# A change to a kernel

A Trainium2 kernel in raw Bass. Each change is traced through the code before it is run; then its result is given, and at the end why.

## The inputs

From the reference program:

~~~python
kernel_name = 'mk_xattn_ffn_d2_seqx_r8_188b6d'
~~~

The reference program's inputs, by name, type and shape:

~~~text
x: float32 [4, 256, 256]
itok_BxS_13_99985: int32 [4, 256]
ctx_2048: float32 [4, 256, 256]
L0_ffn_Wq: float32 [256, 256]
L0_ffn_Wk: float32 [256, 256]
L0_ffn_Wv: float32 [256, 256]
L0_ffn_Wo: float32 [256, 256]
L0_ffn_w_ln1: float32 [256]
L0_ffn_w_ln2: float32 [256]
L0_ffn_Wr: float32 [8, 256]
L0_ffn_Wg: float32 [8, 512, 256]
L0_ffn_Wu: float32 [8, 512, 256]
L0_ffn_Wd: float32 [8, 256, 512]
L1_xattn_w: float32 [256]
L1_xattn_u: float32 [256]
L1_ffn_w1: float32 [1024, 256]
L1_ffn_w2: float32 [256, 1024]
~~~

## The kernel

This version passes the check below. Parts that the changes do not touch are left out, as marked.

~~~python
import concourse.bass as bass
from concourse import mybir
from contextlib import ExitStack
def mixed_block_kernel(nc, x, ids, ctx_t, wqkv_t, wo_t, wr_t, wexp, ln1, ln2, ln2_col, decay, decay_row, bonus, w1_t, w2_t, out):
    F = mybir.dt.float32
    R = mybir.dt.float32r
    BF = mybir.dt.bfloat16
    I32 = mybir.dt.int32
    U32 = mybir.dt.uint32
    ALU = mybir.AluOpType
    ACT = mybir.ActivationFunctionType
    AX = mybir.AxisListType.X
    P = 128
    D = 256
    KC = D // P
    N = x.shape[0]
    NT = N // P
    B = 4
    S = N // B
    TB = S // P
# ... lines 21 to 23 left out
    NE = wexp.shape[0]
# ... lines 25 to 27 left out
    NSLOT = (2 * N + NE * (P - 1)) // P
    NSE = NSLOT + NSLOT % 2
    F1 = w1_t.shape[2]
    FC = F1 // P
    EPS = 1e-5
# ... lines 33 to 35 left out
    with ctx:
# ... lines 37 to 41 left out
        x_sb = sb(base, "x_sb", [P, NT, D])
        res = sb(base, "res", [P, NT, D])
# ... lines 44 to 51 left out
        ident = sb(base, "ident", [P, P])
        ident_b = sb(base, "ident_b", [P, P], BF)
        earlier = sb(base, "earlier", [P, P], BF)
# ... lines 55 to 72 left out
        w_row = sb(base, "w_row", [KC, P])
        t_row = sb(base, "t_row", [KC, KC, S])
# ... lines 75 to 80 left out
        neghalf = sb(base, "neghalf", [P, 2])
        stat6 = sb(base, "stat6", [P, 2, 6])
        mv = sb(base, "mv", [P, 5, NT, 2])
        rs = sb(base, "rs", [P, 5, NT])
        rs_tmp = sb(base, "rs_tmp", [P, 5, NT, 3])
# ... lines 86 to 123 left out
        hc = sb(base, "hc", [P, 2, D])
        RING = 3
        scope_p = ExitStack()
        ring_hi = sb(scope_p, "ring_hi", [P, RING * WE - H // 2 * S])
        q_pack2 = sb(scope_p, "q_pack2", [P, H // 2, S], R)
        ring_lo = sb(scope_p, "ring_lo", [P, RING * WE - H // 2 * S])
# ... lines 130 to 132 left out
        we_hi = sb(scope_w, "we_hi", [P, RING * WE], R)
        we_lo = sb(scope_w, "we_lo", [P, RING * WE], R)
# ... lines 135 to 177 left out
        xg = sb(scope_m, "xg", [P, NSLOT, D])
# ... lines 179 to 209 left out
        bank = [ctx.enter_context(nc.psum_tensor(f"bank{i}", [P, 512], F)) for i in range(8)]
# ... lines 211 to 219 left out
        in_expert = [sem(f"in_expert{i}") for i in range(RING)]
        split_u = sem("split_u")
        split_d = sem("split_d")
        in_rest = [sem(f"in_rest{i}") for i in range(RING)]
# ... lines 224 to 226 left out
        stats_in = [sem(f"stats_in{i}") for i in range(5)]
        rstd_in = [sem(f"rstd_in{i}") for i in range(5)]
# ... lines 229 to 279 left out
        c_x = sem("c_x")
# ... lines 281 to 284 left out
        last_res = sem("last_res")
# ... lines 286 to 288 left out
        w_ready = sem("w_ready")
# ... lines 290 to 305 left out
        c_h = sem("c_h")
        c_tr = sem("c_tr")
# ... lines 308 to 332 left out
        NP = B * H // 2
        HP = H // 2
        HH = HP // 2
        MAX_ROW = 4 * HD - 1
        LEAD = 8
        FRONT = 6
        NM_AT = {max(2, HH * g - 3): g for g in range(1, 2 * B)}
        P_AT = {4: 6, 6: 7}
# ... lines 341 to 347 stand in the diff
        LAST_OUT = 3
# ... lines 349 to 355 stand in the diff
            first, end = ((min(i + LEAD + 1, FRONT + 2 * (i + 1)) if i >= 0 else FRONT) for i in (max(m, 0) - 1, m))
            return range(first, min(end, NP))
        def row_banks(r):
            return bank[0:2] if r < TWO_BANKS and r % 2 == 0 else bank[2:4]
        def row_bank_free(r):
            return 2 * (r - 1) if r < TWO_BANKS else 2 * r
        def where(n):
            return n // H, n % H
        def ep_batch(m, at):
            b, hp = m // HP, m % HP
            return b - 1 if b >= 1 and hp == at else None
        def quad_at(m):
# ... lines 368 to 374 stand in the diff
                                        pos_sf[:, 1, c, :].unsqueeze(2).to_broadcast([P, NT, P]), ALU.is_equal)
        def max_bank(g):
            return bank[5] if g == 0 else bank[EP_Z]
        def out_of(i):
            if i < NT - TB:
                return bank[(EP_X, EP_Y)[i % TB]][:, 0:D]
            return bank[(EP_X, LAST_OUT)[i % TB]][:, 0:D]
        def logits_of(i):
            if i < NT - TB:
                return bank[(EP_X, EP_Y)[i % TB]][:, D:D + NE]
            return bank[EP_Y][:, i % TB * NE:(i % TB + 1) * NE]
        def values_of(b):
            return ctx_sb[:, :, b * S:(b + 1) * S]
# ... lines 388 to 393 stand in the diff
        def _(sp):
            xv = x.rearrange("(i p) d -> p i d", p=P)
            sp.dma_start(x_sb[:, 0:2, :], xv[:, 0:2, :]).then_inc(in_x[0], 16)
            for c in range(2):
                sp.dma_start(ctx_sb[:, :, ctx_half(c)], ctx_t.rearrange("(k p) e f -> p k (e f)", p=P)[:, :, ctx_half(c)])\
                    .then_inc(in_ctx[c], 16)
            sp.dma_start(ids_sb[:, :], ids).then_inc(in_ids, 16)
            for u, tiles in ((1, slice(2, 4)), (2, slice(4, NT))):
                sp.dma_start(x_sb[:, tiles, :], xv[:, tiles, :]).then_inc(in_x[u], 16)
            for dst, src in ((ln1_sb, ln1), (ln2_row, ln2.to_broadcast([P, D])), (ln2_sb, ln2_col), (decay_sb, decay), (w_row, decay_row), (bonus_sb, bonus)):
                sp.dma_start(dst[:, :], src).then_inc(in_small, 16)
# ... lines 405 to 407 left out
            def load_expert(e):
                r = e % RING
# ... lines 410 to 412 left out
            for e in range(RING - 1):
# ... lines 414 to 456 left out
            load_expert(RING - 1)
# ... lines 458 to 470 left out
            for e in range(RING, NE):
                done = sp.value_load(incl_i[0:1, e - RING:e - RING + 1], min_val=0, max_val=NSLOT)
                sp.wait_ge(m_y, done + 1)
                load_expert(e)
            sp.wait_ge(w_ready, W_DONE)
            sp.wait_ge(y_out, 16 * NSLOT)
# ... lines 477 to 487 left out
        def _(pool):
            g = nc.gpsimd
            chain = [0]
            def link(ins):
                chain[0] += 1
                ins.then_inc(pool_chain, 1)
                pool.wait_ge(pool_chain, chain[0])
            def rsqrt(kind, i):
                pool.wait_ge(stats_in[kind], i + 1)
                link(g.tensor_scalar(rs_tmp[:, kind, i, 0:1], mv[:, kind, i, 1:2], EPS, 1.0, ALU.add, ALU.mult))
                return g.tensor_tensor(rs[:, kind, i:i + 1], rs_tmp[:, kind, i, 0:1], neghalf[:, 0:1], ALU.pow)
            link(g.memset(neghalf[:, :], -0.5))
            link(g.memset(ident[:, :], 0.0))
            g.affine_select(out=ident[:, :], in_=ident[:, :], compare_op=ALU.not_equal, fill=1.0,
                            base=0, pattern=[[-1, P]], channel_multiplier=1).then_inc(consts, 1)
            for i in range(2):
                rsqrt(0, i).then_inc(rstd_in[0], 1)
# ... lines 505 to 516 left out
            for i in range(2, NT):
                rsqrt(0, i).then_inc(rstd_in[0], 1)
# ... lines 519 to 537 left out
            for i in range(NT):
                pool.wait_ge(a_y_in, i + 1)
                link(g.tensor_tensor(x_sb[:, i, :], x_sb[:, i, :], a_y[:, i % 2, 0, :], ALU.add))
                g.tensor_tensor(x_sb[:, i, :], x_sb[:, i, :], a_y[:, i % 2, 1, :], ALU.add).then_inc(a_x, 1)
# ... lines 542 to 544 left out
                pool.wait_ge(stats_in[1], i + 1)
                g.tensor_scalar(rs_tmp[:, 1, i, 0:1], mv[:, 1, i, 1:2], EPS, 1.0, ALU.add, ALU.mult)
                link(g.tensor_scalar(rs_tmp[:, 1, i, 1:2], mv[:, 1, i, 1:2], 1.0 + EPS, EPS * EPS, ALU.mult, ALU.add))
                g.tensor_tensor(rs_b[:, i, :], rs_tmp[:, 1, i, 0:2], neghalf[:, :], ALU.pow).then_inc(rstd_in[1], 1)
# ... lines 549 to 567 left out
            link(g.iota(t_row[:, :, :], pattern=[[0, KC], [1, S]], base=0, channel_multiplier=0,
                        allow_small_or_imprecise_dtypes=True))
            g.affine_select(out=t_row[:, :, :], in_=t_row[:, :, :], compare_op=ALU.not_equal, fill=0.0,
                            base=-1, pattern=[[1, KC], [0, S]], channel_multiplier=1).then_inc(consts, 1)
            def split_piece(e, j):
                r = e % RING
                if j == 0:
                    pool.wait_ge(in_expert[r], 16 * (e // RING + 1))
                if j == 4:
                    pool.wait_ge(in_rest[r], 16 * (e // RING + 1))
                piece = slice(r * WE + j * WE // W_PIECES, r * WE + (j + 1) * WE // W_PIECES)
                link(g.tensor_scalar(we_hi[:, piece], we_lo[:, piece].bitcast(F), 1.0, 0.0, ALU.mult, ALU.add))
                last = g.tensor_tensor(we_lo[:, piece], we_lo[:, piece].bitcast(F), we_hi[:, piece].bitcast(F),
                                       ALU.subtract)
                if j == 3:
                    last.then_inc(split_u, 1)
                if j == 5:
                    last.then_inc(split_d, 1)
            def split_expert(e):
                for j in range(W_PIECES):
                    split_piece(e, j)
            split_expert(0)
            for m in range(NP + HP):
                bt = ep_batch(m, EP_WO)
                if bt is not None:
                    tiles = slice(bt * TB, (bt + 1) * TB)
                    pool.wait_ge(stats_in[2], TB * (bt + 1))
                    link(g.tensor_scalar(rs_tmp[:, 2, tiles, 1], rs_tmp[:, 2, tiles, 1], EPS, 1.0, ALU.add, ALU.mult))
                    g.tensor_tensor(rs[:, 2, tiles], rs_tmp[:, 2, tiles, 1], neghalf[:, :], ALU.pow).then_inc(rstd_in[2], 1)
                    if bt + 1 < RING:
                        split_expert(bt + 1)
            pool.wait_ge(route_in, ROUTE_TOK)
            for u in range(2):
                pool.wait_ge(xn_out[u], 16 * (NT // 2))
            pool.wait_ge(stats_in[2], NT)
            pool.wait_ge(last_res, TB)
# ... lines 604 to 615 stand in the diff
                g.indirect_dma_start(y_dram, bass.IndirectOffsetOnAxis(y_row[:, s:s + 1], 0), xg[:, s, :], None)\
                    .then_inc(y_out, 16)
            def c_scale(i):
                last = rsqrt(3, i)
                link(last)
                last = g.tensor_scalar(rs_tmp[:, 3, i, 1:2], mv[:, 3, i, 0:1], rs[:, 3, i:i + 1], -1.0,
                                       ALU.mult, ALU.mult)
                last.then_inc(rstd_in[3], 1)
            def c_times_v(b):
# ... lines 625 to 628 left out
                    pool.wait_ge(c_ytr, TB * (b - 1))
                g.tensor_tensor(e_v[:, b % 2, :, :], e, values_of(b), ALU.mult).then_inc(c_ev, 1)
            def d_round_h(i):
                pool.wait_ge(d_inv_h, i + 1)
                h = q_h[:, i % H_BUF, :]
                g.tensor_tensor(q_deq[:, i, 0:1], q_unit[:, i, 0:1], wmean[:, 0:1], ALU.mult).then_inc(d_deq_h, 1)
                g.tensor_scalar(h, h, q_inv[:, i, 0:1], MAGIC, ALU.mult, ALU.add).then_inc(d_hr, 1)
            def d_round_g(i):
                pool.wait_ge(d_inv_g, i + 1)
# ... lines 638 to 644 stand in the diff
                if i == 5:
                    c_times_v(1)
            c_times_v(2)
            for i in range(2):
                rsqrt(4, i).then_inc(rstd_in[4], 1)
            c_times_v(3)
            for i in range(2, 5):
                rsqrt(4, i).then_inc(rstd_in[4], 1)
            for i in range(H_AHEAD):
                d_round_h(i)
                rsqrt(4, i + 5).then_inc(rstd_in[4], 1)
# ... lines 656 to 660 left out
        def _(act):
            a = nc.scalar
            a.preload_act_table(ACT.Silu)
            def ctx_high(c):
                act.wait_ge(in_ctx[c], 16)
                a.activation(ctx_hi[:, :, ctx_half(c)], ctx_sb[:, :, ctx_half(c)], ACT.Copy).then_inc(ctx_hi_in, 1)
            def a_first(i):
# ... lines 668 to 670 left out
                a.activation(a_hi[:, i % 2, :, :].rearrange("p k n -> p (k n)"), bank[4][:, 0:D],
                             ACT.Copy).then_inc(a_hi_in, 1)
            def a_share(i):
# ... lines 674 to 676 left out
                a.activation(a_u[:, i % 2, :], bank[0][:, 0:D], ACT.Copy, scale=emask[:, 0, i:i + 1]).then_inc(a_u0, 1)
            def a_shares2(i):
# ... lines 679 to 681 left out
                for e in range(2):
                    last = a.activation(a_y[:, i % 2, e, :], bank[2][:, e * D:(e + 1) * D], ACT.Copy,
                                        scale=emask[:, e, i:i + 1])
                last.then_inc(a_y01, 1)
            def b_turned(i):
                act.wait_ge(b_tr, i + 1)
                a.activation(h_t[:, :, i * P:(i + 1) * P], bank[6][:, 0:D].rearrange("p (k n) -> p k n", k=KC),
                             ACT.Copy).then_inc(b_ht, 1)
            def b_high(m):
# ... lines 691 to 694 left out
                a.activation(qk_parts[:, qk, 0, :, :], bank[7][:, :].rearrange("p (k n) -> p k n", k=KC),
                             ACT.Copy, scale=(HD ** -0.5 if qk == 0 else 1.0)).then_inc(b_hi, 1)
# ... lines 697 to 702 left out
            for i in range(NT):
# ... lines 704 to 710 left out
                a.activation(a_acthi[:, i % 2, :, :].rearrange("p k n -> p (k n)"), bank[5][:, 0:D],
                             ACT.Copy).then_inc(a_hi2_in, 1)
# ... lines 713 to 719 left out
                if i == 1:
                    act.wait_ge(wo_mm, WO_TURNED)
                    a.activation(wo_turned, bank[7][:, :], ACT.Copy).then_inc(wo_in, 1)
                if i == 3:
                    act.wait_ge(wo_mm, WO_JOINED)
                    a.activation(wc, bank[7][:, 0:KC * NE].rearrange("p (k e) -> p k e", k=KC), ACT.Copy).then_inc(wo_in, 1)
            b_high(4)
            def v_copy(b):
# ... lines 728 to 732 left out
                for t, src in enumerate(bank[4:6] if b == 0 else bank[EP_X:EP_Y + 1]):
                    a.activation(v_aug[:, b % 2, t, :, 0:HD], src[:, 0:D].rearrange("p (h d) -> p h d", h=H), ACT.Copy)
                    last = a.activation(logit[:, b * TB + t, :], src[:, D:D + NE], ACT.Copy)
                last.then_inc(b_vaug, 1)
            def nm_copy(g):
# ... lines 738 to 740 left out
                a.activation(negmax_t[:, g % 2, :], max_bank(g)[0:H // 2, 0:S], ACT.Copy, scale=-1.0).then_inc(nm_row, 1)
# ... lines 742 to 746 left out
            for m in range(NP + HP):
# ... lines 748 to 763 left out
                if gidx is not None:
# ... lines 765 to 767 left out
                    a.activation(o_t[:, gidx % 4, :], bank[6][:, 0:S], ACT.Copy).then_inc(o_copied, 1)
            for i in (NT - 2, NT - 1):
                act.wait_ge(ep_wo, i + 1)
                a.activation(h_tok[:, i % TB, :], out_of(i), ACT.Square, scale=D ** -0.5, accum_out=rs_tmp[:, 2, i, 1:2])\
                    .then_inc(stats_in[2], 1)
            for i in (NT - 2, NT - 1):
                act.wait_ge(ep_xn, i + 1)
                a.activation(res[:, i, :], out_of(i), ACT.Copy).then_inc(last_res, 1)
# ... lines 776 to 778 left out
            def m_xhigh(s):
# ... lines 780 to 782 left out
                a.activation(xg_hi[:, s % 2, :, :].rearrange("p k n -> p (k n)"), bank[0][:, 0:D],
                             ACT.Copy).then_inc(m_xhi, 1)
# ... lines 785 to 787 left out
            def m_ahigh(s):
                act.wait_ge(m_at, s + 1)
                a.activation(act_hi[:, s % 2, :, :].rearrange("p k n -> p (k n)"), bank[5][:, :],
                             ACT.Copy).then_inc(m_ahi, 1)
            def m_result(s):
                act.wait_ge(m_y, s + 2)
                a.activation(xg[:, s, :], bank[6 + s % 2][:, 0:D], ACT.Copy).then_inc(m_yc, 1)
# ... lines 795 to 797 left out
            for s in range(NSLOT):
                if s + 1 < NSLOT:
                    m_silu(s + 1)
                m_ahigh(s)
                if s + 2 < NSLOT:
# ... lines 803 to 806 left out
            a.activation(p_st[:, :, :, 0:1], ctx_sb[:, :, :].rearrange("p k (b t) -> p b k t", b=B)[:, :, :, 0:1],
                         ACT.Copy, scale=Q_FIRST).then_inc(c_first, 1)
            a.activation(q_st[:, :, :, 0:1], ctx_sb[:, :, :].rearrange("p k (b t) -> p b k t", b=B)[:, :, :, 0:1],
                         ACT.Copy, scale=0.0, bias=Q_FIRST).then_inc(c_first, 1)
            def c_exp(b):
                act.wait_ge(c_tr, TB * (b + 1))
                if b >= 2:
                    act.wait_ge(c_ytr, TB * (b - 1))
                for k in range(KC):
                    last = a.activation(e_now[:, b % 2, k, :], keys_of(b)[:, k, :], ACT.Exp, bias=e_bias[:, k:k + 1])
# ... lines 817 to 819 left out
                a.activation(bank[EXP_BANK[b]][:, :], bank[KEY_BANK[b]][:, :], ACT.Exp).then_inc(c_f, 1)
            def c_divide(i):
                act.wait_ge(c_ytr, i + 1)
                if i >= 2:
                    act.wait_ge(stats_in[4], i - 1)
                a.activation(c_rec[:, i % 2, :], bank[i % 2][:, D:2 * D], ACT.Ln).then_inc(c_ln, 1)
                act.wait_ge(c_ln, i + 1)
                a.activation(c_rec[:, i % 2, :], c_rec[:, i % 2, :], ACT.Exp, scale=-1.0).then_inc(c_guess, 1)
# ... lines 828 to 855 stand in the diff
                c_norm(i)
            c_exp(2)
            for i in range(2, 4):
                c_divide(i)
            c_exp(3)
            for i in range(4, NT):
                c_divide(i)
            a.preload_act_table(ACT.Gelu)
            def d_h_copy(i):
# ... lines 865 to 867 left out
                a.activation(q_ht[:, i % 2, :, :].rearrange("p k n -> p (k n)"), bank[6][:, 0:D],
                             ACT.Copy, bias=-MAGIC).then_inc(d_htc, 1)
# ... lines 870 to 877 left out
            def d_g_copy(i):
# ... lines 879 to 881 left out
                for c in range(2):
                    last = a.activation(q_gt[:, i % 2, 4 * c:4 * c + 4, :].rearrange("p k n -> p (k n)"),
                                        bank[4 + c][:, :], ACT.Copy, bias=-MAGIC)
# ... lines 885 to 894 left out
        def _(dve):
            v = nc.vector
            chain = [0]
            def link(ins):
                chain[0] += 1
                ins.then_inc(dve_chain, 1)
                dve.wait_ge(dve_chain, chain[0])
            def stats(kind, i, src):
                link(v.bn_stats(stat6[:, i % 2, :], src))
                v.bn_aggr(mv[:, kind, i, :], stat6[:, i % 2, :]).then_inc(stats_in[kind], 1)
            def normalise(dst, kind, i, src, factor=None):
                return v.tensor_scalar(dst, src, mv[:, kind, i, 0:1],
                                       rs[:, kind, i:i + 1] if factor is None else factor,
                                       ALU.subtract, ALU.mult)
            def a_norm(i):
                dve.wait_ge(rstd_in[0], i + 1)
                if i >= 2:
                    dve.wait_ge(a_tr, i - 1)
                normalise(a_h[:, i % 2, :], 0, i, x_sb[:, i, :]).then_inc(a_h_in, 1)
            dve.wait_ge(in_x[0], 16)
            for i in range(2):
                stats(0, i, x_sb[:, i, :])
# ... lines 917 to 922 left out
            def expert_masks():
# ... lines 924 to 928 left out
                v.tensor_scalar(emask[:, 0, :], ge[:, 0, :], -1.0, 1.0, ALU.mult, ALU.add)
# ... lines 930 to 932 left out
            def decay_terms():
                dve.wait_ge(in_small, 96)
                v.tensor_scalar(w_neg[:, :], decay_sb[:, :], 0.0, None, ALU.min)
                v.scalar_tensor_tensor(e_bias[:, :], decay_sb[:, :], 0.0, bonus_sb[:, :], ALU.max, ALU.add)
                v.tensor_scalar(w_row[:, :], w_row[:, :], -1.0, 0.0, ALU.mult, ALU.min).then_inc(wkv_row, 1)
# ... lines 938 to 942 left out
            def a_select(i):
# ... lines 944 to 946 left out
                for e in range(1, NE_A):
                    last = v.scalar_tensor_tensor(u, bank[e // 2][:, (e % 2) * D:(e % 2 + 1) * D],
                                                  emask[:, e, i:i + 1], u, ALU.mult, ALU.add)
# ... lines 950 to 963 left out
            def a_others(i):
                dve.wait_ge(a_down, 2 * (i + 1))
                dve.wait_ge(a_y01, i + 1)
                for e in range(2):
                    y = a_y[:, i % 2, e, :]
                    last = v.scalar_tensor_tensor(y, bank[3][:, e * D:(e + 1) * D], emask[:, 2 + e, i:i + 1], y,
                                                  ALU.mult, ALU.add)
                last.then_inc(a_y_in, 1)
            def b_stats(i):
                dve.wait_ge(a_x, i + 1)
                stats(1, i, x_sb[:, i, :])
            def b_norm(i):
                dve.wait_ge(rstd_in[1], i + 1)
                normalise(res[:, i, :], 1, i, x_sb[:, i, :], rs_b[:, i, 0:1])
                if i >= 2:
                    dve.wait_ge(b_tr, i - 1)
                normalise(xn_b[:, i % 2, :], 1, i, x_sb[:, i, :], rs_b[:, i, 1:2]).then_inc(b_xn, 1)
# ... lines 981 to 987 left out
            def weight_total(n):
# ... lines 989 to 991 left out
                last = v.tensor_reduce(wabs[:, half, j:j + 1], raw, AX, ALU.add, apply_absolute_value=True)
                if n == 3:
                    last.then_inc(w_ready, 1)
            def weight_scales():
                dve.wait_ge(w_tot, 1)
                link(v.tensor_scalar(wmean[:, :], bank[0][:, D:D + 2], 1.0 / (F1 * D), EPS, ALU.mult, ALU.max))
                v.reciprocal(wscale[:, :], wmean[:, :]).then_inc(w_ready, 1)
            def quantise(step):
# ... lines 1000 to 1002 left out
                dst = (w1q, w2q)[j][:, :, :].rearrange("p k n -> p (k n)")[:, cols]
                if step == 0:
                    dve.wait_ge(w_ready, W_SCALED)
                    dve.wait_ge(consts, 3)
                const = magic[:, pass_no % 2:pass_no % 2 + 1].to_broadcast([P, W_HALF])
                if pass_no == 0:
                    last = v.scalar_tensor_tensor(raw, raw, wscale[:, j:j + 1], const, ALU.mult, ALU.add)
                elif pass_no == 1:
                    last = v.scalar_tensor_tensor(raw, raw, MAGIC + 1.0, const, ALU.min, ALU.max)
                else:
                    last = v.tensor_tensor(dst, raw, const, ALU.subtract)
                if step == 11:
                    last.then_inc(w_ready, 1)
                elif half == 1 and pass_no < 2:
                    link(last)
            def row_max(m):
# ... lines 1019 to 1022 left out
                for t in range(TB):
                    keys = (t + 1) * P
                    last = v.tensor_tensor_reduce(
                        out=junk[:, m % 4, t * P:t * P + keys], in0=row_banks(m // 2)[h % 2][:, t * P:t * P + keys],
                        in1=causal[:, 2 * P - keys:2 * P], scale=1.0, scalar=-3e38, op0=ALU.add, op1=ALU.max,
# ... lines 1028 to 1038 left out
            for i in range(2, 4):
                stats(0, i, x_sb[:, i, :])
# ... lines 1041 to 1043 left out
            for i in range(4, NT):
                stats(0, i, x_sb[:, i, :])
# ... lines 1046 to 1072 left out
            dve.wait_ge(rstd_in[1], NT)
# ... lines 1074 to 1089 left out
            def ep_add(tiles):
                dve.wait_ge(ep_wo, tiles[-1] + 1)
                for i in tiles:
                    last = v.tensor_tensor(res[:, i, :], out_of(i), res[:, i, :], ALU.add)
                link(last)
                for i in tiles:
                    last = v.bn_stats(stat6[:, i % 2, :], res[:, i, :])
                link(last)
                for i in tiles:
                    last = v.bn_aggr(mv[:, 2, i, :], stat6[:, i % 2, :])
                link(last)
                for i in tiles:
                    v.scalar_tensor_tensor(rs_tmp[:, 2, i, 1:2], mv[:, 2, i, 0:1], mv[:, 2, i, 0:1], mv[:, 2, i, 1:2],
                                           ALU.mult, ALU.add).then_inc(stats_in[2], 1)
            def ep_rms(bt):
                dve.wait_ge(rstd_in[2], bt + 1)
                for i in range(bt * TB, (bt + 1) * TB):
                    if bt >= 1:
                        dve.wait_ge(xn_out[i % 2], 16 * bt)
                    v.scalar_tensor_tensor(x2_n[:, i % 2, :], res[:, i, :] if bt < B - 1 else out_of(i), rs[:, 2, i:i + 1], ln2_row[:, :],
                                           ALU.mult, ALU.mult).then_inc(ep_xn, 1)
            def ep_top(bt):
# ... lines 1112 to 1116 left out
                for i in tiles:
                    last = v.scalar_tensor_tensor(logit[:, i, :], logit[:, i, :], ratio[:, 1, i:i + 1], logits_of(i),
                                                  ALU.mult, ALU.add)
# ... lines 1120 to 1150 left out
            v.tensor_tensor(picked[:, 0:NT, :], onehot[:, 0, :, :], onehot[:, 1, :, :], ALU.add).then_inc(route_in, 1)
# ... lines 1152 to 1155 left out
            link(v.tensor_reduce(nslot[:, :], cmp_e[:, :, :], AX, ALU.add))
            link(v.tensor_tensor_scan(incl[:, :], nslot[:, :], zero8[:, :], 0.0, ALU.add, ALU.add))
            link(v.tensor_tensor(rowbase[:, :], incl[:, :], nslot[:, :], ALU.subtract))
            link(v.scalar_tensor_tensor(rank[:, :, :], rowbase[:, :].unsqueeze(1).to_broadcast([P, NT, NE]), float(P),
                                        bank[1][:, 0:NT * NE].rearrange("p (i e) -> p i e", i=NT), ALU.mult, ALU.add))
# ... lines 1161 to 1163 left out
            link(v.tensor_reduce(pos_f[:, :, :], rank2[:, :, :, :], AX, ALU.add))
# ... lines 1165 to 1170 left out
            v.scalar_tensor_tensor(tok_rel[:, :, :, 0], pos_sf[:, 0, :, :], -float(P), tok_no[:, :, :, 0], ALU.mult, ALU.add)
# ... lines 1172 to 1183 left out
            v.tensor_tensor(gate[:, 0, :], gate[:, 0, :], rs[:, 2, :], ALU.mult).then_inc(gate_d, 1)
            dve.wait_ge(route_mm, SLOTTED)
            link(v.tensor_tensor(y_far[:, :], bank[2][:, 0:NSE], spare_row[:, :], ALU.add))
            link(v.tensor_tensor(y_row[:, :], bank[2][:, NSE:2 * NSE], y_far[:, :], ALU.add))
# ... lines 1188 to 1190 left out
            link(v.tensor_reduce(slot_ef[:, :], cmp_s[:, :, :], AX, ALU.add))
            v.tensor_copy(incl_i[:, :], incl[:, :])
            v.tensor_scalar(slot_e[:, :], slot_ef[:, :], float(NE - 1), 1.0, ALU.min, ALU.add)
            link(v.tensor_scalar(ring_f[:, :], slot_ef[:, :], float(NE - 1), None, ALU.min))
            for e in range(RING, NE, RING):
                link(v.tensor_scalar(wrap_f[:, :], slot_ef[:, :], float(e), float(RING), ALU.is_ge, ALU.mult))
# ... lines 1197 to 1199 left out
            link(v.tensor_scalar(gate[:, 0, :], gate[:, 1, :], 1.0, None, ALU.add))
# ... lines 1201 to 1219 left out
            for s in range(NSLOT):
                m_alow(s)
                if s + 1 < NSLOT:
                    m_gate(s + 1)
                if s + 2 < NSLOT:
                    m_xlow(s + 2)
                for n in DIAG_AT.get(s, ()):
                    last = v.tensor_scalar(gate_d2[:, n % 2, n // 2, :], ident[:, :], gate[:, 2 + n % 2, n // 2:n // 2 + 1], None,
                                           ALU.mult)
                    if n == 2 * NT - 1:
                        last.then_inc(w_ready, 1)
                if W_ABS_AT <= s < W_ABS_AT + 4:
# ... lines 1232 to 1243 stand in the diff
                    dve.wait_ge(c_first, 3)
                f = bank[EXP_BANK[b]][:, :].rearrange("p (k t) -> p k t", k=KC)
                fv = keys_of(b)
                for k in range(KC):
                    last = v.tensor_tensor_scan(q_st[:, b, k, 1:S + 1], w_exp[:, k:k + 1].to_broadcast([P, S]),
                                                f[:, k, :], Q_FIRST, ALU.mult, ALU.add)
                link(v.tensor_tensor(fv, f, values_of(b), ALU.mult))
                for k in range(KC):
                    last = v.tensor_tensor_scan(p_st[:, b, k, 1:S + 1], w_exp[:, k:k + 1].to_broadcast([P, S]),
                                                fv[:, k, :], 0.0, ALU.mult, ALU.add)
                last.then_inc(c_pq, 1)
            def c_result(i):
# ... lines 1256 to 1260 left out
                link(v.tensor_tensor(x_sb[:, i, :], x_sb[:, i, :], low, ALU.subtract))
                link(v.bn_stats(stat6[:, i % 2, :], x_sb[:, i, :]))
                v.bn_aggr(mv[:, 4, i, :], stat6[:, i % 2, :]).then_inc(stats_in[4], 1)
            def d_h_scales(i):
                dve.wait_ge(rstd_in[4], i + 1)
# ... lines 1266 to 1268 left out
                link(normalise(h, 4, i, x_sb[:, i, :]))
                link(v.tensor_reduce(q_top[:, i, 0:1], h, AX, ALU.max, apply_absolute_value=True))
                link(v.tensor_scalar(q_unit[:, i, 0:1], q_top[:, i, 0:1], EPS, 1.0 / 127.0, ALU.max, ALU.mult))
                v.reciprocal(q_inv[:, i, 0:1], q_unit[:, i, 0:1]).then_inc(d_inv_h, 1)
            def d_g_scales(i):
                dve.wait_ge(d_gelu, 2 * (i + 1))
                link(v.tensor_reduce(q_top[:, i, 1:2], q_g[:, i % 3, :], AX, ALU.max, apply_absolute_value=True))
                link(v.tensor_scalar(q_unit[:, i, 1:2], q_top[:, i, 1:2], EPS, 1.0 / 127.0, ALU.max, ALU.mult))
                v.reciprocal(q_inv[:, i, 1:2], q_unit[:, i, 1:2]).then_inc(d_inv_g, 1)
            def d_last(i):
                dve.wait_ge(d_down, i + 1)
                dve.wait_ge(d_deq_g, i + 1)
                if i >= 2:
# ... lines 1282 to 1293 stand in the diff
            for i in range(2, 4):
                c_result(i)
            c_scans(3)
            for i in range(4, NT):
                c_result(i)
                if i < 4 + H_AHEAD:
                    d_h_scales(i - 4)
            for i in range(NT + 2):
# ... lines 1302 to 1308 left out
        def _(pe):
            t_ = nc.tensor
            def mm3(dst, l_hi, l_lo, r_hi, r_lo, start, stop):
                t_.matmul(dst, l_hi, r_hi, start=start, stop=False)
                t_.matmul(dst, l_hi, r_lo, start=False, stop=False)
                return t_.matmul(dst, l_lo, r_hi, start=False, stop=stop)
            def transpose_d(dst, src, chunks=KC, idt=None):
                for k in range(chunks):
                    last = t_.transpose(dst[:, k * P:(k + 1) * P], src[:, k * P:(k + 1) * P],
                                        ident[:, :] if idt is None else idt)
                return last
            def a_product(i, c, hi, lo, dst):
                for k in range(KC):
                    last = mm3(dst, hi[:, i % 2, k, :], lo[:, i % 2, k, :],
# ... lines 1323 to 1354 left out
            def b_product(n, chunks=range(KC)):
# ... lines 1356 to 1364 left out
                for m in chunks:
                    for k in range(KC):
                        last = t_.matmul(bank[7][:, m * S:(m + 1) * S],
# ... lines 1368 to 1371 left out
            def keep_awake(n, dst):
                for _ in range(n):
                    t_.matmul(dst[:, 0:3 * P], ident_b[:, :], causal_t[:, :], start=True, stop=True)
            def stay_awake(n, dst):
                for _ in range(n):
                    t_.matmul(dst[:, 0:P], ident[:, :], ident[:, :], start=True, stop=True)
# ... lines 1378 to 1380 left out
            def score_row_pair(r):
# ... lines 1382 to 1391 left out
                for t in range(TB):
                    for odd in range(2):
                        last = t_.matmul(row_banks(r)[odd][:, t * P:t * P + (t + 1) * P],
# ... lines 1395 to 1398 left out
            def score_col_pair(r):
# ... lines 1400 to 1406 left out
                for odd in range(2):
                    if r >= 1:
                        pe.wait_ge(exp_done, 2 * (r - 1) + odd + 1)
                    t_.matmul(bank[4 + odd][:, 0:3 * P], ident_b[:, :], causal_t[:, :], start=True, stop=False)
                for odd in range(2):
                    t_.matmul(bank[4 + odd][:, 0:S], k[parts[odd], j, 0:P], q[parts[odd], j, :], start=False, stop=False)
                for odd in range(2):
                    t_.matmul(bank[4 + odd][:, S:S + P], k[parts[odd], j, P:S], q[parts[odd], j, P:S],
                              start=False, stop=True).then_inc(st_done, 1)
            def turn_wo():
                pe.wait_ge(in_attn_w, 48)
                for m in range(KC):
                    for k in range(KC):
                        last = t_.transpose(bank[7][:, (m * KC + k) * P:(m * KC + k + 1) * P],
                                            wo[:, k, m * P:(m + 1) * P], ident[:, :])
                last.then_inc(wo_mm, 1)
            def join_weights():
                pe.wait_ge(wr_scaled, 1)
                pe.wait_ge(wo_in, WO_TURNED)
                for k in range(KC):
                    for m in range(KC):
                        last = t_.matmul(bank[7][:, k * NE:(k + 1) * NE], wo_turned[:, (m * KC + k) * P:(m * KC + k + 1) * P],
# ... lines 1429 to 1437 left out
            for i in range(NT):
# ... lines 1439 to 1443 left out
                if i == NT - 1:
                    pe.wait_ge(consts, 2)
                    keep_awake(8, bank[0])
# ... lines 1447 to 1465 left out
            def v_proj(b, dst, tiles=range(TB)):
                for t in tiles:
                    if b == 0 and t == 1:
                        pe.wait_ge(nm_row, 1)
                    for k in range(KC):
                        last = t_.matmul(dst[t][:, 0:D + NE],
# ... lines 1472 to 1475 left out
            def max_rows(g):
# ... lines 1477 to 1483 left out
                for t in range(TB):
                    last = t_.transpose(max_bank(g)[0:H // 2, t * P:(t + 1) * P], negmax[:, b % 2, t, half], ident[:, :])
                last.then_inc(nm_tr, 1)
            def weighted_values(g):
# ... lines 1488 to 1495 left out
                dst = bank[6]
                for half in range(TB):
                    for n in range(4 * g, 4 * g + 4):
# ... lines 1499 to 1501 left out
                        if half == 0:
                            t_.matmul(dst[r, 0:S], v_aug[:, b % 2, 0, h, :], E[:, 0:S], start=True, stop=False)
                        else:
                            t_.matmul(dst[r, P:S], v_aug[:, b % 2, 1, h, :], E[:, S:S + P], start=False, stop=True)\
                                .then_inc(av_done, 1)
            def ep_turn_o(bt):
                pe.wait_ge(o_copied, 4 * (bt + 1))
                pe.wait_ge(b_vaug, min(bt + 2, B))
                if bt >= 1:
                    pe.wait_ge(stats_in[2], TB * bt)
                    pe.wait_ge(ep_lgc, bt)
                for t in range(TB):
                    for gr in range(H // 4):
                        last = t_.transpose(bank[(EP_X, EP_Y)[t]][:, gr * P:(gr + 1) * P], o_t[:, gr, t * P:(t + 1) * P],
                                            ident[:, :])
# ... lines 1517 to 1523 left out
            def ep_logits(bt):
                pe.wait_ge(ep_htc, bt + 1)
                for t in range(TB):
                    for k in range(KC):
                        last = t_.matmul(logits_of(bt * TB + t), ho_t[:, t, k, :], wc[:, k, :],
                                         start=(k == 0), stop=(k == KC - 1))
                last.then_inc(ep_lg, 1)
            def ep_out_sum(i):
                for k in range(KC):
                    t_.matmul(out_of(i), ho_t[:, i % TB, k, :], wo[:, k, 0:D], start=(k == 0), stop=False)
                t_.matmul(out_of(i), ident[:, :], res[:, i, :], start=False, stop=True).then_inc(ep_wo, 1)
            def ep_out_logits(bt):
                pe.wait_ge(ep_htc, bt + 1)
                for t in range(TB):
                    for k in range(KC):
                        last = t_.matmul(bank[(EP_X, EP_Y)[t]][:, 0:D + NE], ho_t[:, t, k, :], wo[:, k, :],
# ... lines 1540 to 1549 left out
            for m in range(NP + HP):
                b, hp = m // HP, m % HP
                if m == 0:
                    pe.wait_ge(b_vaug, 1)
                    keep_awake(4, bank[4])
                if m < NP:
                    score_col_pair(m)
                if m == 0:
                    pe.wait_ge(b_ht, NT - 1)
                    keep_awake(3, bank[6])
# ... lines 1560 to 1564 left out
                for at, piece in ((EP_OT, ep_turn_o), (EP_HT, ep_turn_h)):
                    bt = ep_batch(m, at)
                    if bt is not None:
                        if bt == B - 1:
                            pe.wait_ge(max_done, 2 * NP)
                            keep_awake(2 if at == EP_OT else 5, bank[2])
                        piece(bt)
                bt = ep_batch(m, EP_WO)
                if bt is not None:
                    if bt < B - 1:
                        ep_out_logits(bt)
                    else:
                        keep_awake(2, bank[2])
# ... lines 1578 to 1580 left out
                if hp == V_AT and b + 1 < B:
                    pe.wait_ge(b_vaug, b + 1)
                    if b >= 1:
                        pe.wait_ge(stats_in[2], TB * b)
# ... lines 1585 to 1597 left out
            t_.matmul(bank[1][:, 0:(NT + 1) * NE], earlier[:, :], flat, start=True, stop=False)
            for i in range(NT):
                reps = NT - i
                last = t_.matmul(bank[1][:, (i + 1) * NE:(NT + 1) * NE].rearrange("p (i e) -> p i e", i=reps),
# ... lines 1602 to 1605 left out
            keep_awake(8, bank[6])
            for n in range(2 * NT):
# ... lines 1608 to 1610 left out
                last = t_.matmul(bank[2][:, 0:2 * NSE], slot_oh[:, c, i, :], slot_val[:, c, i, :, :].rearrange("p h s -> p (h s)"),
# ... lines 1612 to 1618 left out
            def place_of(s):
                return pe.value_load(slot_r[0:1, s:s + 1], min_val=0, max_val=(RING - 1) * WE)
# ... lines 1621 to 1641 left out
            keep_awake(20, bank[6])
# ... lines 1643 to 1653 left out
            for s in range(NSLOT):
                if s + 1 < NSLOT:
# ... lines 1656 to 1661 left out
                if s + 1 < NSLOT:
                    m_up(s + 1, 1, r_next)
                if s == W_MEAN_AT:
                    pe.wait_ge(w_ready, W_SUMMED)
                    pe.wait_ge(m_xlo, s + 2)
                    for half in range(2):
                        last = t_.matmul(bank[0][:, D:D + 2], ones_f[:, :], wabs[:, half, :],
                                         start=(half == 0), stop=(half == 1))
                    last.then_inc(w_tot, 1)
                if s == W_MEAN_AT + 1:
                    pe.wait_ge(w_ready, W_SCALED)
                if s + 2 < NSLOT:
                    m_transpose(s + 2)
                    r_after = place_of(s + 2)
                    splits_after = splits_of(s + 2)
                m_down(s, r_now)
                if s + 2 < NSLOT:
                    r_now, r_next = r_next, r_after
                    splits, splits_next = splits_next, splits_after
                else:
                    r_now, splits = r_next, splits_next
            pe.wait_ge(m_yc, NSLOT)
# ... lines 1684 to 1707 stand in the diff
                                     start=False, stop=(tt == TB - 1 and k == KC - 1))
                last.then_inc(c_tr, 1)
            def c_result(i):
                b, tt = i // TB, i % TB
                if tt == 0:
                    pe.wait_ge(c_pq, b + 1)
                    pe.wait_ge(c_ev, b + 1)
# ... lines 1715 to 1721 stand in the diff
                        dst = bank[i % 2][:, (1 - j) * D + k * P:(1 - j) * D + (k + 1) * P]
                        t_.matmul(dst, st[:, b, k, cols], ident[:, :], start=True, stop=False)
                        last = t_.matmul(dst, now[:, b % 2, k, cols], ident[:, :], start=False, stop=True)
                last.then_inc(c_ytr, 1)
            def d_h_turn(i):
                pe.wait_ge(d_hr, i + 1)
                if i >= 1:
                    pe.wait_ge(d_htc, i)
                transpose_d(bank[6], q_h[:, i % H_BUF, :]).then_inc(d_htr, 1)
            def d_up_products(i):
                pe.wait_ge(d_htc, i + 1)
                for c in range(2):
                    if i >= 1:
                        pe.wait_ge(d_gelu, 2 * (i - 1) + c + 1)
                    for k in range(KC):
                        last = t_.matmul(bank[2 + c][:, :], q_ht[:, i % 2, k, :], w1q[:, k, c * 512:(c + 1) * 512],
# ... lines 1738 to 1746 left out
            def d_down_products(i):
                pe.wait_ge(d_gtc, i + 1)
                if i >= 2:
                    pe.wait_ge(d_out, i - 1)
                elif i == 1:
                    pe.wait_ge(stats_in[4], NT - 1)
                for j in range(FC):
                    last = t_.matmul(bank[7 - i % 2 * 7][:, 0:D], q_gt[:, i % 2, j, :], w2q[:, j, :],
# ... lines 1755 to 1772 stand in the diff
                c_result(i)
            for i in range(6, NT):
                c_keys(i)
            for i in range(2, 6):
                c_result(i)
            pe.wait_ge(w_ready, W_DONE)
            pe.wait_ge(c_pq, B)
            for i in range(6, NT):
# ... lines 1781 to 1792 left out
def kernel(**inputs):
# ... lines 1794 to 1798 left out
    P, D = 128, 256
    x = arr("x")
    wg, wu, wd = arr("L0_ffn_Wg"), arr("L0_ffn_Wu"), arr("L0_ffn_Wd")
    NE, INTER = wg.shape[0], wg.shape[1]
# ... lines 1803 to 1839 left out
~~~

## The check

Each version is built for the chip and then run in the instruction-level simulator with its race detector on. The run must end, and the outputs must be finite and agree with the reference within bounds. A version can fail by a data race, a semaphore race, a deadlock, NaN or inf, wrong values, a read of memory that it has not written, or a refusal by the build. The simulator fills memory that was never written with NaN and refuses most reads of bytes that still belong to an earlier tile.

## Change 1, to the kernel above

~~~diff
--- before.py
+++ after.py
@@ -341,7 +341,6 @@
         W_LOAD_AT, W_ABS_AT, W_MEAN_AT, W_QUANT_AT = 1, 3, 8, 9
         W_UP = 2 * KC * INTER
         W_PIECES = 6
-        SPLIT_AT = NSLOT - W_PIECES - 1
         EP_OT, EP_HT, EP_WO, EP_ADD, EP_RMS = 1, 2, 3, 4, 6
         V_AT = 6
         TWO_BANKS = V_AT + LEAD
@@ -349,7 +348,8 @@
         ROUTE_PICKED, ROUTE_ROW, ROUTE_VAL, ROUTE_TOK, ROUTE_POS = 1, 2, 4, 7, 8
         RANKED, SLOTTED = 1, 2
         WO_TURNED, WO_JOINED = 1, 2
-        W_DIAG, W_SUMMED, W_SCALED, W_DONE = 1, 2, 3, 4
+        W_DIAG, W_SUMMED, W_SCALED, W_RESIDUAL, W_DONE = 1, 2, 3, 4, 5
+        RESIDUAL_AT = {17: (0, 1), 18: (2, 3), 19: (4, 5), 20: (6, 7)}
         DIAG_AT = {0: range(0, 6), 1: range(6, 12), 2: range(12, 16)}
         EP_X, EP_Y, EP_Z = 0, 1, 7
         def rows_at(m):
@@ -368,7 +368,8 @@
             g = m // 2 - 1
             return g if m % 2 == 0 and 0 <= g < NP // 2 else None
         KEY_BANK = [4, 5, 7, 3]
-        SUM_BANK = [0, 1, 2, 3, 7, 0, 1, 3]
+        SUM_BANK = [0, 1, 7, 3]
+        AHEAD_H = 4
         EXP_BANK = [6, 2, 6, 2]
         def slot_onehot(engine, c):
             return engine.tensor_tensor(slot_oh[:, c, :, :], iota_p[:, :].unsqueeze(1).to_broadcast([P, NT, P]),
@@ -388,6 +389,8 @@
         def ctx_half(c):
             return slice(c * NE_A * D // 2, (c + 1) * NE_A * D // 2)
         wo_turned = qk_parts[:, 0, 0, :, :].rearrange("p k n -> p (k n)").bitcast(F)
+        def sum_of(i):
+            return bank[SUM_BANK[i % 4]][:, i // 4 * D:(i // 4 + 1) * D]
         def keys_of(b):
             return bank[KEY_BANK[b]][:, :].rearrange("p (k t) -> p k t", k=KC)
         @block.sync
@@ -604,12 +607,10 @@
             for s in range(NSLOT):
                 if s >= GATHERS:
                     pool.wait_ge(xg_in[s % GATHERS], 16 * (s // GATHERS))
-                    if s > SPLIT_AT:
-                        split_piece(RING, s - SPLIT_AT - 1)
                 g.indirect_dma_start(xg[:, s, :], None, xn_dram,
                                      bass.IndirectOffsetOnAxis(slot_tok[:, s:s + 1], 0))\
                     .then_inc(xg_in[s % GATHERS], 16)
-            for e in range(RING + 1, NE):
+            for e in range(RING, NE):
                 split_expert(e)
             for s in range(NSLOT):
                 pool.wait_ge(m_yc, s + 1)
@@ -638,7 +639,10 @@
                 g.tensor_scalar(q_g[:, i % 3, :], q_g[:, i % 3, :], q_inv[:, i, 1:2], MAGIC,
                                 ALU.mult, ALU.add).then_inc(d_gr, 1)
                 g.tensor_tensor(q_deq[:, i, 1:2], q_unit[:, i, 1:2], wmean[:, 1:2], ALU.mult).then_inc(d_deq_g, 1)
-            for i in range(NT):
+            for i in range(AHEAD_H):
+                pool.wait_ge(stats_in[3], i + 1)
+                g.tensor_tensor(rs[:, 3, i:i + 1], rs_tmp[:, 3, i, 0:1], neghalf[:, 0:1], ALU.pow).then_inc(rstd_in[3], 1)
+            for i in range(AHEAD_H, NT):
                 c_scale(i)
                 if i == 4:
                     c_times_v(0)
@@ -828,28 +832,22 @@
             def c_norm(i):
                 act.wait_ge(rstd_in[3], i + 1)
                 act.wait_ge(c_x, i + 1)
-                if i >= 2:
-                    act.wait_ge(c_tr, i - 1)
+                act.wait_ge(c_tr, max(AHEAD_H, i - 1))
                 a.activation(hc[:, i % 2, :], x_sb[:, i, :], ACT.Identity, scale=rs[:, 3, i:i + 1],
                              bias=rs_tmp[:, 3, i, 1:2]).then_inc(c_h, 1)
             def c_copy(i):
                 act.wait_ge(stats_in[3], i + 1)
-                a.activation(x_sb[:, i, :], bank[SUM_BANK[i]][:, 0:D], ACT.Copy).then_inc(c_x, 1)
-            c_copy(0)
-            c_copy(1)
-            c_norm(0)
-            c_copy(2)
-            c_norm(1)
-            c_copy(3)
+                a.activation(x_sb[:, i, :], sum_of(i), ACT.Copy).then_inc(c_x, 1)
+            for i in range(3):
+                c_copy(i)
             c_exp(0)
-            c_norm(2)
-            c_copy(4)
-            c_norm(3)
+            for i in range(3, 6):
+                c_copy(i)
             c_exp(1)
-            for i in (4, 5):
-                c_copy(i + 1)
-                c_norm(i)
+            c_copy(6)
+            c_norm(4)
             c_copy(7)
+            c_norm(5)
             c_divide(0)
             c_divide(1)
             for i in range(6, 8):
@@ -1232,12 +1230,27 @@
                     weight_total(s - W_ABS_AT)
                 if s == W_MEAN_AT:
                     weight_scales()
+                for i in RESIDUAL_AT.get(s, ()):
+                    if i == 0:
+                        dve.wait_ge(last_res, TB)
+                    last = v.tensor_tensor(x_sb[:, i, :], x_sb[:, i, :], res[:, i, :], ALU.add)
+                    if i == NT - 1:
+                        last.then_inc(w_ready, 1)
                 if W_QUANT_AT <= s < W_QUANT_AT + 12:
                     quantise(s - W_QUANT_AT)
             def c_moments(i):
                 dve.wait_ge(c_sum, i + 1)
-                link(v.bn_stats(stat6[:, i % 2, :], bank[SUM_BANK[i]][:, 0:D]))
-                v.bn_aggr(mv[:, 3, i, :], stat6[:, i % 2, :]).then_inc(stats_in[3], 1)
+                link(v.bn_stats(stat6[:, i % 2, :], sum_of(i)))
+                last = v.bn_aggr(mv[:, 3, i, :], stat6[:, i % 2, :])
+                if i < AHEAD_H:
+                    link(last)
+                    last = v.tensor_scalar(rs_tmp[:, 3, i, 0:1], mv[:, 3, i, 1:2], EPS, 1.0, ALU.add, ALU.mult)
+                last.then_inc(stats_in[3], 1)
+            def c_first_norm(i):
+                dve.wait_ge(rstd_in[3], i + 1)
+                if i >= 2:
+                    dve.wait_ge(c_tr, i - 1)
+                normalise(hc[:, i % 2, :], 3, i, sum_of(i)).then_inc(c_h, 1)
             def c_scans(b):
                 dve.wait_ge(c_f, b + 1)
                 if b == 0:
@@ -1282,12 +1295,17 @@
                     dve.wait_ge(out_done[i % 2], 16 * (i // 2))
                 v.scalar_tensor_tensor(x_out[:, i % 2, :], bank[7 - i % 2 * 7][:, 0:D],
                                        q_deq[:, i, 1:2], x_sb[:, i, :], ALU.mult, ALU.add).then_inc(d_out, 1)
-            for i in range(5):
+            for i in range(4):
                 c_moments(i)
+                if i >= 1:
+                    c_first_norm(i - 1)
+            c_first_norm(3)
             c_scans(0)
-            for i in range(5, NT):
+            for i in range(4, 6):
                 c_moments(i)
             c_scans(1)
+            for i in range(6, NT):
+                c_moments(i)
             for i in range(2):
                 c_result(i)
             c_scans(2)
@@ -1684,24 +1702,22 @@
             pe.wait_ge(wkv_row, 1)
             pe.wait_ge(consts, 3)
             def c_residual(i):
-                if i >= 5:
-                    pe.wait_ge(c_x, (1, 2, 4)[i - 5])
-                dst = bank[SUM_BANK[i]][:, 0:D]
-                t_.matmul(dst, ident[:, :], x_sb[:, i, :], start=True, stop=False)
-                t_.matmul(dst, ident[:, :], res[:, i, :], start=False, stop=False)
+                t_.matmul(sum_of(i), ident[:, :], x_sb[:, i, :], start=(i < 4), stop=False)
             def c_experts(i):
                 pe.wait_ge(yc_in[i % YB], 16 * (i // YB + 1))
-                dst = bank[SUM_BANK[i]][:, 0:D]
+                dst = sum_of(i)
                 for c in range(2):
                     last = t_.matmul(dst, gate_d2[:, c, i, :], yc[:, i % YB, c, :], start=False, stop=(c == 1))
                 last.then_inc(c_sum, 1)
+            def c_bias(b):
+                t_.matmul(keys_of(b), w_row[:, :], t_row[:, :, :], start=True, stop=False)
             def c_keys(i):
                 b, tt = i // TB, i % TB
                 dst = keys_of(b)
                 if i in (4, 6):
-                    pe.wait_ge(c_x, i + 1 if i == 4 else NT)
-                if tt == 0:
-                    t_.matmul(dst, w_row[:, :], t_row[:, :, :], start=True, stop=False)
+                    pe.wait_ge(c_x, 7 if i == 4 else NT)
+                if tt == 0 and b >= 2:
+                    c_bias(b)
                 pe.wait_ge(c_h, i + 1)
                 for k in range(KC):
                     last = t_.matmul(dst[:, k, tt * P:(tt + 1) * P], hc[:, i % 2, k * P:(k + 1) * P], ident[:, :],
@@ -1715,7 +1731,7 @@
                 if i >= 2:
                     pe.wait_ge(stats_in[4], i - 1)
                 else:
-                    pe.wait_ge(c_x, i + 6)
+                    pe.wait_ge(c_x, i + 5)
                 cols = slice(tt * P, (tt + 1) * P)
                 for j, (st, now) in enumerate(((q_st, e_now), (p_st, e_v))):
                     for k in range(KC):
@@ -1755,18 +1771,22 @@
                                      start=(j == 0), stop=(j == FC - 1))
                 last.then_inc(d_down, 1)
             pe.wait_ge(last_res, TB)
-            pe.wait_ge(w_ready, W_DIAG)
-            for i in range(5):
+            pe.wait_ge(w_ready, W_RESIDUAL)
+            for i in range(NT):
                 c_residual(i)
-            keep_awake(10, bank[6])
-            for i in range(4):
+            for b in range(2):
+                c_bias(b)
+            keep_awake(4, bank[6])
+            for i in range(3):
                 c_experts(i)
             c_keys(0)
-            c_experts(4)
-            for i in range(5, NT):
-                c_keys(i - 4)
-                c_residual(i)
+            c_experts(3)
+            c_keys(1)
+            for i in range(4, 6):
                 c_experts(i)
+            for i in range(2):
+                c_keys(2 + i)
+                c_experts(6 + i)
             for i in range(4, 6):
                 c_keys(i)
             for i in range(2):
~~~

### Trace

1. Hunks in order.
 - Constants: `SPLIT_AT` goes. `w_ready` gains `W_RESIDUAL` = 4 and `W_DONE` becomes 5. `RESIDUAL_AT` covers s = 17..20.
 - `SUM_BANK = [0, 1, 7, 3]`, `AHEAD_H = 4`, and `sum_of(i)`: tiles i and i+4 share a bank, in columns 0:256 and 256:512.
 - Pool: the split of expert 3 moves after the gathers. For i < 4, `pow` takes its input from `rs_tmp[:, 3, i, 0:1]`, written by DVE.
 - ACT: `c_norm` only for i >= 4, and copies reordered.
 - DVE: `x_sb += res` inside the slot loop, longer `c_moments`, new `c_first_norm`, new order.
 - PE: one residual matmul per tile, `c_bias` for batches 0 and 1 up front, changed `c_x` counts, new order.

2. Do the `w_ready` counts hold? DVE increments at n = 15 (s = 2), at n = 3 of `weight_total` (s = 6), in `weight_scales` (s = 8), at residual tile 7 (s = 20), and at quantise step 11 (s = 20, after the residual line). That is 1, 2, 3, 4, 5 from one engine. NT = 8 gives N = 1024. The width of `zero8` suggests NE = 8, hence NSLOT = 3064 // 128 = 23, so s = 20 is reached.

3. Is `x_sb + res` written before it is read? DVE waits `last_res` >= TB before tile 0. Tiles 0..5 of `res` come from DVE's own `ep_add`, linked long before. PE waits `w_ready` >= `W_RESIDUAL` before `c_residual`. `c_copy(i)` overwrites `x_sb` after `stats_in[3]`, which follows `c_sum` and so the PE read. These bytes are ordered.

4. Written bits. `c_residual(0..3)` run with start=True on banks 0, 1, 7, 3, clearing the bits of each whole 2 KiB bank. The Trainium skill's PSUM page states that a later matmul without the flag overwrites where the bit is clear. Tiles 4..7 with start=False therefore overwrite columns 256:512, and the expert matmuls then accumulate. No later start=True hits those banks before `c_keys(4)` on bank 7 (after `c_x` 7), `c_keys(6)` on bank 3 (after `c_x` 8), and `c_result` on banks 0 and 1 (after `c_x` 5 and 6). Values are right. `c_bias` starts banks 4 and 5, and the keys add onto them.

5. Does `c_h` have a semaphore race, with DVE raising it four times and ACT afterwards? ACT's first raise, `c_norm(4)`, waits `c_tr` >= max(4, 3) = 4, and `c_keys(3)` raises that only after `c_h` >= 4. Hence no mixing. Slot reuse in `hc`: tile 2 waits `c_tr` 1, tile 3 waits 2, tiles 4 and 5 wait 4, tile 6 waits 5. Each covers its predecessor's reader.

6. Scalars. In `c_moments(i < 4)` `bn_aggr` is linked before `tensor_scalar` reads `mv`, and the latter raises `stats_in[3]`. Pool waits it before `pow`, and DVE waits `rstd_in[3]` before `normalise`. For i >= 4 `c_scale` supplies both `rs` and the bias. All are written first.

7. Deadlock walk. PE: experts 0..2, keys 0 (`c_h` 1), experts 3, keys 1 (`c_h` 2), experts 4, 5, keys 2, experts 6, keys 3, experts 7. DVE: moments 0, 1, norm 0, moments 2, norm 1, moments 3 (`c_sum` 4, after keys 0, which needs norm 0 only), norm 2 (`c_tr` 1), norm 3 (`c_tr` 2), scans 0 (`c_f` 1 from `c_exp(0)`, which follows copies 0..2 and `c_tr` 2). Then ACT copies 3..5 need stats 6 and DVE gives moments 4, 5. `c_exp(1)` needs `c_tr` 4; copy 6, norm 4, copy 7, norm 5 follow moments 6, 7. Keys 4 need `c_x` 7 and `c_h` 5. No cycle shows. Pool's later `split_expert(3)` depends on loads gated by `m_y` of earlier experts, and the gathers no longer wait on a split, so that also moves forward.

8. Bank sharing: who orders accesses to the two halves? The PSUM page warns that two engines on one bank × quadrant at once collide even at disjoint columns, reads against reads included, and that the guard must be by bank. Take tiles 3 and 7 in bank 3. ACT reads `sum_of(3)` in `c_copy(3)`, queued after `c_exp(0)`. PE writes `sum_of(7)` in `c_experts(7)`, after keys 3. Its waits are `yc_in` and, through keys 3, `c_h` >= 4. `c_h` 4 comes from DVE's `c_first_norm(3)`, which waits `rstd_in[3]` and `c_tr` 2 only. None of these implies `c_x` >= 4. Both accesses cover all 128 partitions of bank 3.

9. Is it likely in time as well? `c_exp(0)` starts at `c_tr` 2 and runs two exponentials plus a whole-bank one before `c_copy(3)`. Norm 3 is released by the same `c_tr` 2, after which PE runs keys 3 and experts 7. The two meet in a similar window. Likewise `c_experts(4)` against `c_copy(0)` in bank 0: the `c_h` 2 wait covers DVE but nothing covers ACT.

10. A second pair: `c_copy(i)` on ACT waits `stats_in[3]` >= i+1, and after that same event DVE's `c_first_norm(i)` reads `sum_of(i)` through Pool's `rstd_in[3]`. Neither waits on the other, so two reads of one bank lie unordered. Before the change DVE did not come back to a tile's sum after its statistics, and the old tiles 5..7 waited `c_x` 1, 2, 4 before reusing a bank; those waits went from `c_residual`.

11. Does the surrounding code separate banks by semaphore? `pe.wait_ge(m_xlo, s + 2)` before bank 0 columns D:D+2, and `W_SCALED` before the transposes from `m_transpose(11)` on, guard disjoint columns of one bank. The final copy of `out_of(i)` waits `ep_xn` although both sides only read. The discipline exists there and is missing for the new halves.

12. Weighing. Arithmetic, counts, slots and progress all close. What remains is an unordered PE write and ACT read in banks 0, 1, 7, 3, plus the DVE/ACT read pair. Bytes are disjoint in the PE case, so a detector that works by bytes alone would let it through; that is the doubt. The forecast is a PSUM bank conflict, first around `c_copy` against `c_first_norm` or the upper-half `c_experts`.

Verdict before the run: it fails with a data race (chance of passing: 42 in 100).

### Result

The version failed with a data race.

~~~text
PsumBankConflict: PSUM bank conflict (core 0): DVE READ(bank0) and the earlier Activation READ(bank0) both use PSUM bank 0, partitions 0-31, and nothing orders them: the earlier instruction is Activation instruction #273 and engine DVE is only synchronized with Activation instructions through #269.
Prior Instruction I-1608 : ACT Activation wait:S[stats_in3]>=1 out=[dt.float32@x_sb_set:[[2048, 128], [1, 256]]] in=[dt.float32@bank0_set:[[512, 128], [1, 256]], 0, 1, 0] func=ActivationFunctionType.Copy  update:S[c_x]++1
Current Instruction I-2720 : DVE TensorScalarPtr wait:S[rstd_in3]>=1 out=[dt.float32@hc_set:[[512, 128], [1, 256]]] in=[dt.float32@bank0_set:[[512, 128], [1, 256]], dt.float32@mv_set+48:[[80, 128], [1, 1]], dt.float32@rs_set+24:[[40, 128], [1, 1]]] op0=AluOpType.subtract reverse0=False op1=AluOpType.mult reverse1=False apply_transpose=False is_tensor_scalar_addr=False is_scalar_tensor_tensor=False is_tensor_tensor_scan=False negate_second_output=False  update:S[c_h]++1
  F
~~~

## Trying a fix

Step 10 found this pair: DVE I-2720 is `c_first_norm(0)`, waiting only `rstd_in3`; ACT I-1608 is `c_copy(0)`, waiting `stats_in3`; both read bank 0. Awaiting `c_x` before the normalise also makes `c_h` imply the copy, which closes step 8's pairs on PE.

~~~diff
--- before.py
+++ after.py
@@ -1248,4 +1248,5 @@
                 last.then_inc(stats_in[3], 1)
             def c_first_norm(i):
+                dve.wait_ge(c_x, i + 1)
                 dve.wait_ge(rstd_in[3], i + 1)
                 if i >= 2:
~~~

Each bank now goes statistics, copy, normalise. `c_experts(4)` and `c_experts(5)` follow `c_h` 2, `c_experts(6)` follows 3 and `c_experts(7)` follows 4, so both lower-half readers are done. The new risk is a cycle: `c_first_norm(3)` needs `c_copy(3)`, behind `c_exp(0)`, which needs `c_tr` 2 and so only `c_h` 2; that closes. A left-out wait in `c_exp` or a later hidden fault remains the doubt. Chance of passing: 82 in 100.

The patched version stopped with an error in the simulator.

~~~text
RuntimeError: I-7053: start=False matmul into bank0 outside an open accumulation group in that PSUM bank (none started, already stopped, or the data belongs to another group): missing start=True?
~~~

### A second try, on top of the first

The first try removed the bank conflict; a fault hidden behind it now shows. A matmul with `start=False` reached bank 0 with no group open. In bank 0, `c_residual(0)` starts a group, `c_residual(4)` joins it with `start=(i < 4)` false, and `c_experts(0)` ends it with `stop=(c == 1)`. That sequence already precedes the earlier failure, so the refused matmul is in `c_experts(4)`, which comes after the stop. The same holds for tiles 5, 6 and 7 in banks 1, 7 and 3. The shared start in `c_residual` set it off. Each upper half can have its own group, begun once the lower half has been read. Emitting its residual with `start=True` inside `c_experts` supplies that, and leaves no half read from an open group.

~~~diff
--- before.py
+++ after.py
@@ -1704,6 +1704,8 @@
             pe.wait_ge(consts, 3)
             def c_residual(i):
-                t_.matmul(sum_of(i), ident[:, :], x_sb[:, i, :], start=(i < 4), stop=False)
+                t_.matmul(sum_of(i), ident[:, :], x_sb[:, i, :], start=True, stop=False)
             def c_experts(i):
+                if i >= 4:
+                    c_residual(i)
                 pe.wait_ge(yc_in[i % YB], 16 * (i // YB + 1))
                 dst = sum_of(i)
@@ -1774,5 +1776,5 @@
             pe.wait_ge(last_res, TB)
             pe.wait_ge(w_ready, W_RESIDUAL)
-            for i in range(NT):
+            for i in range(4):
                 c_residual(i)
             for b in range(2):
~~~

Each tile now has one group from `start=True` to the second expert matmul. The later residuals fall after `c_h` 2, 3 and 4, which already imply the copy and the normalise of the lower half, so clearing that bank's bits harms nothing. `c_copy(i)` still follows `c_sum`, so `x_sb` is read before it is overwritten. No semaphore count changes. The remaining risk is a further fault later in the phase, in left-out lines. Chance of passing: 85 in 100.

The patched version passed the check.

The run confirms that the printed waits order both lower-half readers and the upper-half writes, and that one group per tile is accepted; it was not run on a chip. The `c_x` wait cures the bank conflict. The second patch only satisfies the simulator's group rule, and it gives up the early residual matmuls of tiles 4 to 7. No run tested the second patch without the new `c_x` wait.

## Why change 1 failed

The deciding rule is in the Trainium skill's PSUM page: two engines on one bank and quadrant need an order, reads against reads included. It measured ScalarE with VectorE reads raising `PSUM_COLLISION`, with mostly wrong data. A chip is harmed whenever the reads overlap; whether Pool's `pow` delays DVE past the copy was not run.

Before the change, ACT's `c_norm` read `x_sb`, DVE did not return to a sum after its `bn_stats`, and `c_x` waits guarded the reuse of banks.

The second rule comes from the simulator's refusal: for the sums of this kernel, whose matmuls cover all 128 partitions, a `start=False` matmul needs an open accumulation group in its bank, and `stop=True` closes it. Before the change each tile opened its own group. On a chip, that page says, the stop flag has no observable effect, so the written-bits arithmetic of step 4 does not show wrong values there.

The trace in hindsight. Step 10 decided the first failure; step 12 left open which pair comes first, and the message settled that for this run.

Steps 8 and 9 named a further fault, the upper-half `c_experts` against `c_copy`. By the printed waits it is there, but no run shows it alone; in the patched version `c_h` implies the copy.

Step 4 followed the written bits and overlooked that the lower half's `stop=True` closes the bank's group before the upper half's expert matmuls. So step 12's list of what remains was incomplete for this check.

Step 2 took NE = 8 from the name `zero8`, a guess. Step 8 leans on `yc_in`, whose loads are left out.

To carry over. When a change gives an engine a new read or write in a PSUM bank and quadrant that another engine also uses, check that a wait, direct or through other engines, orders the two accesses; a common wait on the producer's event does not. When two tiles come to share a bank, check also, for this simulator, that neither one's stop closes the group that the other still adds to.
